# A change to a kernel

A Trainium2 kernel in raw Bass. Each change is traced through the code before it is run; then its result is given, and at the end why.

## The reference

~~~python
import numpy as np
import jax
import jax.numpy as jnp
def _softmax(x, axis=-1):
    return jax.nn.softmax(x, axis=axis)
def _gelu(x):
    return jax.nn.gelu(x, approximate=True)
def _silu(x):
    return jax.nn.silu(x)
def _sigmoid(x):
    return jax.nn.sigmoid(x)
def _layernorm(x, axis=-1, eps=1e-05):
    m = jnp.mean(x, axis=axis, keepdims=True)
    v = jnp.var(x, axis=axis, keepdims=True)
    return (x - m) / jnp.sqrt(v + eps)
def _scatter_add(tgt, idx, src, axis=0):
    return tgt.at[idx].add(src)
def _segment_sum(src, seg, n):
    return jax.ops.segment_sum(src, seg, n)
kernel_name = 'mk_adj_resnorm_d1_adj_r2_d9d0b1'
def setup_inputs(seed: int=0):
    np.random.seed(seed)
    _w = jnp.asarray
    def _rec_inputs():
        import jax
        import jax.numpy as jnp
        _gk = jax.random.key(seed)
        x = -0.0005207 + 1.001 * jax.random.normal(jax.random.fold_in(_gk, 1), (8192, 128), jnp.float32)
        _a = jax.random.bernoulli(jax.random.fold_in(_gk, 2), 0.000488281, (8192, 8192))
        _a = jnp.logical_or(_a, jnp.swapaxes(_a, -1, -2))
        _a = jnp.logical_or(_a, jnp.eye(8192, dtype=bool))
        _af = _a.astype(jnp.float32)
        adj = _af
        return (x, adj)
    x, adj = _rec_inputs()
    def _L0_gnn_setup():
        import jax, jax.numpy as jnp
        import numpy as np
        NEG_INF = -9000000000000000.0
        NEG_SLOPE = 0.2
        key = jax.random.key(seed)
        k1, k2, k3, k4 = jax.random.split(key, 4)
        N, d_in, d_out = (4096, 128, 128)
        x = jax.random.normal(k1, (N, d_in), dtype=jnp.float32)
        adj = jax.random.randint(k2, (N, N), 0, 2).astype(jnp.float32)
        W = jax.random.normal(k3, (d_in, d_out), dtype=jnp.float32) * (1.0 / np.sqrt(d_in))
        a = jax.random.normal(k4, (2 * d_out,), dtype=jnp.float32) * (1.0 / np.sqrt(2 * d_out))
        return {'x': x, 'adj': adj, 'W': W, 'a': a}
    _L0_gnn_all = _L0_gnn_setup()
    _L0_gnn_in = {k: v for k, v in _L0_gnn_all.items() if k in ('W', 'a')}
    del _L0_gnn_all
    return {'x': x, 'adj': adj, 'L0_gnn_W': _L0_gnn_in['W'], 'L0_gnn_a': _L0_gnn_in['a']}
def reference(x, adj, L0_gnn_W, L0_gnn_a):
    import jax
    import jax.numpy as jnp
    def _L0_gnn_ref(x, adj, W, a):
        import jax, jax.numpy as jnp
        import numpy as np
        NEG_INF = -9000000000000000.0
        NEG_SLOPE = 0.2
        d_out = W.shape[1]
        Wh = x @ W
        e_src = Wh @ a[:d_out]
        e_dst = Wh @ a[d_out:]
        e = jax.nn.leaky_relu(e_src[:, None] + e_dst[None, :], NEG_SLOPE)
        N = Wh.shape[0]
        mask = (adj > 0) | jnp.eye(N, dtype=bool)
        e = jnp.where(mask, e, NEG_INF)
        alpha = jax.nn.softmax(e, axis=1)
        h = alpha @ Wh
        return h
    x = _layernorm(x + _L0_gnn_ref(x, adj, L0_gnn_W, L0_gnn_a), axis=-1)
    return x
_drawn_inputs = setup_inputs
def setup_inputs(seed=0):
    import zlib
    import numpy as np
    out = dict(_drawn_inputs(seed))
    spreads = {}
    factors = {}
    for name, (base, spread) in spreads.items():
        noise = np.random.default_rng([zlib.crc32(name.encode()), seed]).standard_normal(out[name].shape)
        drawn = base * np.exp(spread * noise) if base else spread * noise
        out[name] = jnp.asarray(drawn.astype(out[name].dtype))
    for name, factor in factors.items():
        out[name] = (out[name] * factor).astype(out[name].dtype)
    return out
~~~

## The kernel

This version passes the check below. Parts that the changes do not touch are left out, as marked.

~~~python
import concourse.bass as bass
from concourse import mybir
from contextlib import ExitStack
def gat_resnorm_kernel(nc: bass.Bass, x_dram: bass.AP, adj_dram: bass.AP, w_dram: bass.AP, a_dram: bass.AP,
                       out_dram: bass.AP):
    fp32 = mybir.dt.float32
    i32 = mybir.dt.int32
    u32 = mybir.dt.uint32
    u8 = mybir.dt.uint8
    ALU = mybir.AluOpType
    ACT = mybir.ActivationFunctionType
    AX = mybir.AxisListType
    P = 128
    N, D = x_dram.shape
    SLOPE = 0.2
    EPS = 1e-5
    RT = N // P
    Q = 4
    H = 2
    S = P // Q
    K = 4
    TB = H * K
    BR = TB * P
    NB = N // BR
    GR = K * P
    LU = 2
    UNITS = H // LU
# ... lines 28 to 34 stand in the diff
    MT = 2
    PR = 10
    TR = 2
# ... lines 38 to 49 stand in the diff
    TINY = 1e-30
# ... lines 51 to 56 stand in the diff
    adj_tile_rows = adj_dram.rearrange("(n b h r k) j -> r n b h k j", **nodes)
    out_tile_rows = out_dram.rearrange("(n b h r k) d -> r n b h k d", **nodes)
    def quadrant(b):
        return slice(b * S, (b + 1) * S)
    ctx = ExitStack()
    with ctx:
        def sb(name, shape, dt):
            return ctx.enter_context(nc.sbuf_tensor(name, shape, dt))
        def sem(name):
            return ctx.enter_context(nc.semaphore(name))
        adj_sb = sb("adj_sb", [P, AR, K * Q, CQ], fp32)
        mask_sb = sb("mask_sb", [P, MB, LU, GR * K], u8)
        mask_t = sb("mask_t", [P, MT, GR], u32)
        rho = sb("rho", [P, 2, GR], fp32)
        whv = sb("whv", [P, RT, DS], fp32)
        pt = sb("pt", [P, PR, GR], fp32)
        x_sb = sb("x_sb", [P, NG, K, D], fp32)
# ... lines 74 to 77 left out
        ident = sb("ident", [P, P], fp32)
        turn = sb("turn", [P, D + 1], fp32)
        w_sb = sb("w_sb", [P, D], fp32)
# ... lines 81 to 98 stand in the diff
        den = sb("den", [P, K], fp32)
        rden = sb("rden", [P, K], fp32)
        stats = sb("stats", [P, K, 6], fp32)
# ... lines 102 to 118 left out
        w_mean = sb("w_mean", [P, 2], fp32)
        w_sq = sb("w_sq", [P, D], fp32)
# ... lines 121 to 127 stand in the diff
        t_row = adj_sb[:, row_slots:2 * row_slots, :, :].rearrange("p s m c -> p (s m c)")
        w_x = whv.rearrange("p t d -> p (t d)")[:, 0:N].rearrange("p (k d) -> p k d", d=D)
        mask_bytes = [mask_t[:, k, :].bitcast(u8).rearrange("p (i k) -> p i k", k=K) for k in range(MT)]
        eye_bytes = eye[:, :, :].bitcast(u8).rearrange("p k (i l) -> p k i l", l=K)
        acc = [ctx.enter_context(nc.psum_tensor(f"acc{p}", [P, GR], fp32)) for p in range(2)]
        turned = ctx.enter_context(nc.psum_tensor("turned", [P, 2, GR], fp32))
# ... lines 134 to 156 stand in the diff
        eye_ready = sem("eye_ready")
        turn_ready = sem("turn_ready")
# ... lines 159 to 173 stand in the diff
        shift_ready = sem("shift_ready")
        s_psum = sem("s_psum")
        row_ready = sem("row_ready")
        above_ready = sem("above_ready")
# ... lines 178 to 189 stand in the diff
        rho_rows_ready = sem("rho_rows_ready")
        rho_out = sem("rho_out")
        rho_in = [sem(f"rho_in{k}") for k in range(2)]
        mask_half_ready = sem("mask_half_ready")
        mask_ready = sem("mask_ready")
        mask_t_ready = sem("mask_t_ready")
# ... lines 196 to 233 left out
        SLOTS = NG * NC
        MASKS = SLOTS * UNITS
        TILES = NG * RT
        O_ALL = 16 * Q * (NG - 1)
        O_LAST = 16 * Q * 2
# ... lines 239 to 243 left out
            return range((p - NG + 1) * K // 2, (p - NG + 2) * K // 2)
        def span_of(p):
# ... lines 246 to 266 stand in the diff
                            o_sb[quadrant(b), :, :].rearrange("p k d -> p (k d)")[:, columns]).then_inc(o_last, 16)
# ... lines 268 to 284 stand in the diff
            sp.wait_ge(o_ready, NG)
            for b in range(Q):
# ... lines 287 to 290 left out
            with sp.If(is_wide > 0):
                sp.wait_ge(o_out, O_ALL)
                sp.wait_ge(o_last, O_LAST)
                sp.dma_start(w_x, x_dram.rearrange("(k p) d -> p k d", p=P)).then_inc(w_x_in, 16)
# ... lines 295 to 302 left out
                with sp.Fori(0, NB) as n:
                    for a in range(TB):
# ... lines 305 to 310 left out
                        for b in range(Q):
                            sp.dma_start(out_tile_rows[:, bass.ds(n, 1), b, h, k, :],
                                         w_o[quadrant(b), :]).then_inc(w_out, 16)
                sp.wait_ge(w_out, 16 * Q * RT)
# ... lines 315 to 317 left out
        def _(pool):
            nc.gpsimd.memset(ident[:, :], 0.0).then_inc(zeroed, 1)
# ... lines 320 to 342 stand in the diff
            def spread_rho(g):
                if g >= 2:
                    pool.wait_ge(pt_ready, (g - 1) * RT)
                pool.dma_start(rho[:, g % 2, :],
                               rho_dram[g * K:(g + 1) * K, :].rearrange("a i -> (a i)").unsqueeze(0)
                               .broadcast_to([P, GR])).then_inc(rho_in[g % 2], 16)
            def store(g):
                pool.wait_ge(o_ready, g + 1)
                for b in range(Q):
                    pool.dma_start(out_rows[g // H, g % H, b],
                                   o_sb[quadrant(b), :, :].rearrange("p k d -> p (k d)")).then_inc(o_out, 16)
            spread_rho(1)
            for g in range(NG - 1):
                if g + 2 < NG:
                    spread_rho(g + 2)
# ... lines 358 to 368 stand in the diff
                        act.wait_ge(mask_ready, (s - AR + 1) * UNITS)
# ... lines 370 to 420 stand in the diff
                    act.wait_ge(turned_ready, g)
                nc.scalar.copy(ht[:, :], acc[g % 2][:, :]).then_inc(ht_ready, 1)
            def take_last_sums(half):
                if half == 0:
# ... lines 425 to 429 left out
                nc.scalar.copy(ht[:, columns], last_ps[half][:, columns]).then_inc(ht_ready, 1)
            def std_of(p):
                act.wait_ge(var_ready, p + 1)
                nc.scalar.activation(std[:, span_of(p)], mv[:, span_of(p), 1], ACT.Sqrt,
                                     bias=eps_sb[:, :]).then_inc(std_ready, 1)
            def normalise(p, tiles):
                act.wait_ge(rstd_ready, min(p + 1, NG))
                if p > 0:
                    act.wait_ge(o_out, 16 * Q * group_of(p))
                for a in tiles:
# ... lines 440 to 451 stand in the diff
                                         scale=-(1.0 - SLOPE)).then_inc(rhocol_ready, 1)
                elif g > 0 and c == 3:
                    take_sums(g - 1)
                elif g > 0 and c == 4:
                    std_of(g - 1)
                elif g > 0 and c == 6:
                    normalise(g - 1, range(K))
                elif g == LOOK and c == 7:
                    act.wait_ge(wide_ready, 1)
# ... lines 461 to 469 left out
            with act.If(is_wide > 0):
                with act.Fori(0, RT) as r:
                    act.wait_ge(w_scores, r + 1)
                    nc.scalar.activation(e_row, e_row, ACT.Exp, bias=w_max[:, 2:3], accum_out=w_den[:, 0:1])
                    nc.scalar.activation(w_exp[:, :], w_self[:, 1:2], ACT.Exp, bias=w_max[:, 2:3]).then_inc(w_nums, 1)
                    for k in range(RT):
                        act.wait_ge(w_tr, r * RT + (k + 1))
                        if k >= PR:
                            act.wait_ge(w_mult, r * RT + (k - PR + 1))
                        nc.scalar.copy(pt[:, k % PR, 0:P], tr[k % TR][:, 0:P]).then_inc(w_copied, 1)
                    act.wait_ge(w_pxt_psum, r + 1)
                    nc.scalar.copy(w_pxt[:, :], tr[0][:, 0:P]).then_inc(w_pxt_ready, 1)
                    act.wait_ge(w_var_ready, r + 1)
                    nc.scalar.activation(w_std[:, 0:1], w_var[:, :], ACT.Sqrt, scale=1.0 / D,
                                         bias=eps_sb[:, :]).then_inc(w_std_ready, 1)
        @block.vector
        def _(dve):
# ... lines 487 to 503 stand in the diff
                last = nc.vector.tensor_copy(eye_bytes[:, k, :, k], ident[:, :])
            last.then_inc(eye_ready, 1)
# ... lines 506 to 555 stand in the diff
                    dve.wait_ge(pt_ready, (w - MT + 1) * K)
                nc.vector.transpose(mask_t[:, w % MT, :], mask_sb[:, m % MB, l, :].bitcast(u32)
                                    ).then_inc(mask_t_ready, 1)
                if g == c * H + h:
                    dve.wait_ge(mask_t_ready, w + 1)
# ... lines 561 to 564 left out
            def numerators(n):
                g, t, w, k = n // RT, n % RT, n // K, n % K
                if k == 0:
                    dve.wait_ge(mask_t_ready, w + 1)
                    if g == w // H % NC * H + w % H:
                        dve.wait_ge(diag_ready, g + 1)
# ... lines 571 to 583 stand in the diff
            def clear_denominators(p):
                tiles = tiles_of(p)
                dve.wait_ge(turned_ready, p + 1)
                nc.vector.tensor_scalar(den[:, span_of(p)].rearrange("p (b u) -> p b u", u=2),
                                        turned_tiles[:, tiles[0] // 2:(tiles[-1] + 1) // 2, :, D], TINY, None,
# ... lines 589 to 592 left out
            def add_residual(p):
# ... lines 594 to 597 left out
                for a in tiles_of(p):
                    last = nc.vector.scalar_tensor_tensor(out=y[:, a, :], in0=turned_tiles[:, a // 2, a % 2, 0:D],
# ... lines 600 to 602 left out
            def row_stats(p):
                dve.wait_ge(y_ready, p + 1)
                for a in tiles_of(p):
                    last = nc.vector.bn_stats(stats[:, a, :], y[:, a, :])
                last.then_inc(stats_ready, 1)
            def row_variances(p):
                dve.wait_ge(stats_ready, p + 1)
                for a in tiles_of(p):
                    last = nc.vector.bn_aggr(mv[:, a, :], stats[:, a, :])
                last.then_inc(var_ready, 1)
# ... lines 613 to 615 left out
            def shifts(p):
                dve.wait_ge(inv_ready, p + 1)
                dve.wait_ge(var_ready, p + 1)
                nc.vector.scalar_tensor_tensor(out=shift[:, span_of(p)], in0=mv[:, span_of(p), 0], scalar=-1.0,
                                               in1=rstd[:, span_of(p)], op0=ALU.mult, op1=ALU.mult
                                               ).then_inc(rstd_ready, 1)
            transpose_mask(0)
            for n in range(TILES):
                numerators(n)
                if n % K == 0 and n // K + 1 < SLOTS * H:
# ... lines 626 to 650 stand in the diff
                    invert_denominators(g - 1)
                elif g > 0 and t == 22:
                    add_residual(g - 1)
                elif g > 0 and t == 23:
                    row_stats(g - 1)
                elif g > 0 and t == 24:
# ... lines 657 to 661 left out
                elif g == LOOK and t == 40:
                    dve.wait_ge(wide_ready, 1)
# ... lines 664 to 733 left out
            with dve.If(is_wide > 0):
# ... lines 735 to 737 left out
                with dve.Fori(0, NB) as n:
                    for h in range(H):
# ... lines 740 to 742 left out
                        tiles = t_row_tiles[:, bass.ds(n, 1), h, :, :, :].rearrange("p n k b r -> p (n k) b r")
                        nc.vector.tensor_copy(tiles, wide_ps.rearrange("p (k b r) -> p k b r", k=K, b=Q)
                                              ).then_inc(w_trow_ready, 1)
                        dve.wait_ge(w_trow_ready, n * H + (h + 1))
# ... lines 747 to 751 left out
        def _(pe):
            def idle_turns(count):
                for _ in range(count):
                    nc.tensor.transpose(wh_ps[WH - 1][:, 0, 0:P], ident[:, :], ident[:, :])
            def transpose_x(t):
                wait_x(pe, t)
                if t >= TR:
                    pe.wait_ge(xt_ready, t - TR + 1)
                for k in range(K):
                    last = nc.tensor.transpose(tr[t % TR][:, k * P:(k + 1) * P], x_sb[:, t, k, :], ident[:, :])
# ... lines 762 to 800 stand in the diff
                    pe.wait_ge(row_ready, 1)
                elif t == 0:
                    pe.wait_ge(ht_ready, g - 1)
                pe.wait_ge(pt_ready, n + 1)
                nc.tensor.matmul(acc[g % 2][:, :], whv[:, t, 0:D], pt[:, n % PR, :],
                                 start=t == 0, stop=t == RT - 1).then_inc(pt_used, 1)
            def aggregate_half(n, half):
# ... lines 808 to 812 left out
                last = nc.tensor.matmul(last_ps[half][:, columns], whv[:, t, 0:D], pt[:, n % PR, columns],
                                        start=t == 0, stop=t == RT - 1)
                if half == 1:
                    last.then_inc(pt_used, 1)
                elif t == RT - 1:
                    last.then_inc(half_summed, 1)
            def turn_sums(p):
                g = group_of(p)
                if g > 0:
# ... lines 822 to 828 stand in the diff
                                            turn[:, :], start=True, stop=True)
                last.then_inc(turned_ready, 1)
            for n in range(TILES - LAST):
                if n < TILES - RT:
                    aggregate(n)
# ... lines 834 to 848 stand in the diff
                    pe.wait_ge(wide_ready, 1)
                    is_wide = pe.value_load(wide[0:1, 0:1], min_val=0, max_val=1)
# ... lines 851 to 857 left out
            with pe.If(is_wide > 0):
                with pe.Fori(0, NB * H) as c:
                    pe.wait_ge(w_tnext_ready, c + 1)
                    for k in range(K):
                        last = nc.tensor.transpose(wide_ps[:, k * P:(k + 1) * P],
# ... lines 863 to 902 left out
~~~

## The check

Each version is built for the chip and then run in the instruction-level simulator with its race detector on. The run must end, and the outputs must be finite and agree with the reference within bounds. A version can fail by a data race, a semaphore race, a deadlock, NaN or inf, wrong values, a read of memory that it has not written, or a refusal by the build. The simulator fills memory that was never written with NaN and refuses most reads of bytes that still belong to an earlier tile.

## Change 1, to the kernel above

~~~diff
--- before.py
+++ after.py
@@ -28,7 +28,7 @@
     NG = N // GR
     NC = NB
     CQ = BR // Q
-    DS = D + 2
+    DS = D
     FD = D - 1
     AR = 4
     MB = 3
@@ -38,12 +38,10 @@
     XT = 4
     WB = 2
     NX = RT // K
-    FIRST = RT // WB
-    VC = 4
-    EARLY = 48
-    ES = EARLY // K
-    PRODUCTS = NX - ES
-    HELD = 15
+    FIRST = 5
+    SPREAD = 2
+    MARGIN = 8.0
+    HALVES = 4
     LAST = 8
     HALF = GR // 2
     RANGE = 40.0
@@ -51,6 +49,7 @@
     LOW = -1e30
     MASK_SCALE = 2.0 ** -23
     nodes = dict(b=Q, h=H, r=S, k=K)
+    x_rows = x_dram.rearrange("(n b h r k) d -> n h b r (k d)", **nodes)
     x_pairs = x_dram.rearrange("(n b u h r k) d -> n u b r h (k d)", b=Q, u=H // 2, h=2, r=S, k=K)
     out_rows = out_dram.rearrange("(n b h r k) d -> n h b r (k d)", **nodes)
     adj_rows = adj_dram.rearrange("(n b h rk) j -> n h rk b j", b=Q, h=H, rk=P)
@@ -81,18 +80,19 @@
         w_ext = sb("w_ext", [P, D + 1], fp32)
         a_row = sb("a_row", [P, 2, D], fp32)
         wa_prod = sb("wa_prod", [P, 2, D], fp32)
-        wa_row = sb("wa_row", [P, D], fp32)
         w_mid = sb("w_mid", [P, 1], fp32)
         st = sb("st", [P, 2, RT], fp32)
         q = sb("q", [P, RT], fp32)
-        v = sb("v", [P, RT], fp32)
         above = sb("above", [P, RT], fp32)
         rho_col = sb("rho_col", [P, P], fp32)
         rho_rows = sb("rho_rows", [RT, P], fp32)
         tmax_p = sb("tmax_p", [P, 1], fp32)
         tmax = sb("tmax", [P, 1], fp32)
-        tneg_p = sb("tneg_p", [P, 1], fp32)
-        tneg = sb("tneg", [P, 1], fp32)
+        top = sb("top", [P, 1], fp32)
+        ends = sb("ends", [P, 2], fp32)
+        off = sb("off", [P, 2], fp32)
+        off_p = sb("off_p", [P, 1], fp32)
+        off_all = sb("off_all", [P, 1], fp32)
         wide = sb("wide", [P, 1], i32)
         shift8 = sb("shift8", [P, 1], fp32)
         shift2 = sb("shift2", [P, 1], fp32)
@@ -121,7 +121,6 @@
         w_var = sb("w_var", [P, 1], fp32)
         w_std = sb("w_std", [P, 2], fp32)
         xt = [ht[:, :], y.rearrange("p k d -> p (k d)"), o_sb.rearrange("p k d -> p (k d)"), rho[:, 1, :]]
-        products = [pt[:, PR - PRODUCTS + k, :].rearrange("p (k d) -> p k d", k=K) for k in range(PRODUCTS)]
         x_rows_sb = x_sb.rearrange("p (n h) k d -> p n (h k) d", h=H)
         row_slots = N // (K * Q * CQ)
         e_row = adj_sb[:, 0:row_slots, :, :].rearrange("p s m c -> p (s m c)")
@@ -134,23 +133,24 @@
         proj = ctx.enter_context(nc.psum_tensor("proj", [P, 4, GR], fp32))
         turned_tiles = turned.rearrange("p b (u c) -> p b u c", u=2)
         tr = [proj[:, k, :] for k in range(TR)]
+        wh_steps = [t.rearrange("p b (w c) -> p (b w) c", w=WB) for t in (proj[:, 2:4, :], turned[:, :, :])]
         wh_ps = [t.rearrange("p (w c) -> p w c", w=WB)[:, :, 0:D + 1]
                  for t in (proj[:, 2, :], proj[:, 3, :], turned[:, 0, :], turned[:, 1, :])]
         WH = len(wh_ps)
-        wa_ps = acc[0][:, 0:D]
         tmax_ps = acc[0][:, D:D + P]
         s_ps = acc[1][:, :]
         rho_t_ps = tr[0]
-        tneg_ps = tr[1][:, 0:P]
+        off_ps = tr[1][:, 0:P]
         wide_ps = proj[:, 2, :]
         last_ps = [acc[(NG - 1) % 2], proj[:, 2, :]]
         rho_dram = nc.dram_tensor("rho_dram", (RT, P), fp32, kind="Internal").ap()
-        x_in = [sem(f"x_in{u}") for u in range(NX // 2)]
+        x_in = [sem(f"x_in{t}") for t in range(2)]
+        x_pair_in = [sem(f"x_pair_in{u}") for u in range(NX // 2)]
         x_pool_in = [sem(f"x_pool_in{u}") for u in range(NX // 2)]
         w_in = sem("w_in")
         a_in = sem("a_in")
         adj_in = [sem(f"adj_in{k}") for k in range(AR)]
-        adj_unit_in = [sem(f"adj_unit_in{k}") for k in range(UNITS)]
+        adj_half_in = [sem(f"adj_half_in{l}") for l in range(LU)]
         zeroed = sem("zeroed")
         ident_ready = sem("ident_ready")
         eye_zeroed = sem("eye_zeroed")
@@ -159,15 +159,11 @@
         consts_ready = sem("consts_ready")
         wmid_step = sem("wmid_step")
         wext_ready = sem("wext_ready")
-        wa_psum = sem("wa_psum")
-        wa_row_ready = sem("wa_row_ready")
         xt_psum = sem("xt_psum")
         xt_ready = sem("xt_ready")
         wh_psum = sem("wh_psum")
         wh_taken = sem("wh_taken")
-        products_ready = sem("products_ready")
-        t_late_ready = sem("t_late_ready")
-        st_ready = sem("st_ready")
+        scores_ready = sem("scores_ready")
         tmaxp_ready = sem("tmaxp_ready")
         tmax_spread = sem("tmax_spread")
         tmax_ready = sem("tmax_ready")
@@ -178,12 +174,11 @@
         rhocol_ready = sem("rhocol_ready")
         v_ready = sem("v_ready")
         q_ready = sem("q_ready")
-        ones_ready = sem("ones_ready")
-        whv_ready = sem("whv_ready")
-        tneg_step = sem("tneg_step")
-        tnegp_ready = sem("tnegp_ready")
-        tneg_spread = sem("tneg_spread")
-        tneg_ready = sem("tneg_ready")
+        ends_ready = sem("ends_ready")
+        off_step = sem("off_step")
+        offp_ready = sem("offp_ready")
+        off_spread = sem("off_spread")
+        off_ready = sem("off_ready")
         wide_ready = sem("wide_ready")
         rho_first = sem("rho_first")
         rho_t_psum = sem("rho_t_psum")
@@ -246,21 +241,26 @@
             return slice(tiles_of(p)[0], tiles_of(p)[-1] + 1)
         def group_of(p):
             return min(p, NG - 1)
-        def load_x(queue, u, b, landed):
+        def load_x(queue, t, b):
+            queue.dma_start(x_sb[quadrant(b), t, :, :].rearrange("p k d -> p (k d)"),
+                            x_rows[t // H, t % H, b]).then_inc(x_in[t], 16)
+        def load_x_pair(queue, u, b, landed):
             queue.dma_start(x_sb[quadrant(b), 2 * u:2 * u + 2, :, :].rearrange("p h k d -> p h (k d)"),
                             x_pairs[2 * u // H, 2 * u % H // 2, b]).then_inc(landed, 16)
         def wait_x(engine, t):
-            engine.wait_ge(x_in[t // 2], 16 * (Q - 1))
-            engine.wait_ge(x_pool_in[t // 2], 16)
+            if t < 2:
+                engine.wait_ge(x_in[t], 16 * Q)
+            else:
+                engine.wait_ge(x_pair_in[t // 2], 16 * 2)
+                engine.wait_ge(x_pool_in[t // 2], 16 * 2)
         def adj_piece(s, b, first, count):
             n, h, c = s // NC // H, s // NC % H, s % NC
             return adj_rows[n, h, :, :, c * BR + b * CQ + first:c * BR + b * CQ + first + count]
         def load_adj(queue, s, b):
             queue.dma_start(adj_sb[quadrant(b), s % AR, :, :], adj_piece(s, b, 0, CQ)).then_inc(adj_in[s % AR], 16)
-        def load_adj_unit(queue, k, b):
-            width = LU * P
-            queue.dma_start(adj_sb[quadrant(b), 0, :, k * width:(k + 1) * width], adj_piece(0, b, k * width, width)
-                            ).then_inc(adj_unit_in[k], 16)
+        def load_adj_half(queue, l, b):
+            queue.dma_start(adj_sb[quadrant(b), 0, :, l * P:(l + 1) * P], adj_piece(0, b, l * P, P)
+                            ).then_inc(adj_half_in[l], 16)
         def store_last(queue, p, b):
             columns = slice((p - NG + 1) * HALF, (p - NG + 2) * HALF)
             queue.dma_start(out_rows[NB - 1, H - 1, b, :, columns],
@@ -268,17 +268,29 @@
         block = ctx.enter_context(nc.Block())
         @block.sync
         def _(sp):
-            for u in range(NX // 2):
-                for b in range(2):
-                    load_x(nc.sync, u, b, x_in[u])
-            for k in range(UNITS):
-                for b in range(2):
-                    load_adj_unit(nc.sync, k, b)
+            for t in range(2):
+                for b in range(Q):
+                    load_x(nc.sync, t, b)
+            for b in range(2):
+                load_adj_half(nc.sync, 0, b)
+            for b in range(2):
+                load_x_pair(nc.sync, 1, b, x_pair_in[1])
+            for b in range(2):
+                load_adj_half(nc.sync, 1, b)
+            for b in range(2):
+                load_x_pair(nc.sync, 2, b, x_pair_in[2])
             for s in range(1, SLOTS):
                 if s >= AR:
                     sp.wait_ge(mask_ready, (s - AR + 1) * UNITS)
                 for b in range(2):
                     load_adj(nc.sync, s, b)
+                if s < AR:
+                    for b in range(2):
+                        load_x_pair(nc.sync, s + 2, b, x_pair_in[s + 2])
+                    if s == AR - 1:
+                        for u in range(AR + 2, NX // 2):
+                            for b in range(2):
+                                load_x_pair(nc.sync, u, b, x_pair_in[u])
                 if s == (LOOK + 1) * NC:
                     sp.wait_ge(wide_ready, 1)
                     is_wide = sp.value_load(wide[0:1, 0:1], min_val=0, max_val=1)
@@ -320,23 +332,14 @@
             pool.wait_ge(zeroed, 1)
             nc.gpsimd.affine_select(out=ident[:, :], in_=ident[:, :], compare_op=ALU.not_equal, fill=1.0, base=0,
                                     pattern=[[-1, P]], channel_multiplier=1).then_inc(ident_ready, 1)
-            for u in range(NX // 2):
-                load_x(nc.gpsimd, u, 3, x_pool_in[u])
+            for u in range(1, 3):
+                for b in range(2, Q):
+                    load_x_pair(nc.gpsimd, u, b, x_pool_in[u])
             nc.gpsimd.memset(eye[:, :, :], 0).then_inc(eye_zeroed, 1)
-            pool.wait_ge(wa_row_ready, 1)
-            for k in range(PRODUCTS):
-                wait_x(pool, ES + k)
-                nc.gpsimd.tensor_tensor(products[k], x_sb[:, ES + k, :, :],
-                                        wa_row[:, :].unsqueeze(1).broadcast_to([P, K, D]),
-                                        ALU.mult).then_inc(products_ready, 1)
-            pool.wait_ge(ones_ready, 1)
-            pool.wait_ge(v_ready, 1)
-            for k in range(0, RT, VC):
-                if k == EARLY:
-                    pool.wait_ge(ones_ready, 2)
-                piece = whv[:, k:k + VC, 0:D]
-                nc.gpsimd.tensor_tensor(piece, piece, v[:, k:k + VC].unsqueeze(2).broadcast_to([P, VC, D]),
-                                        ALU.mult).then_inc(whv_ready, 1)
+            for u in range(3, NX // 2):
+                pool.wait_ge(xt_ready, 2 * u - 4)
+                for b in range(2, Q):
+                    load_x_pair(nc.gpsimd, u, b, x_pool_in[u])
             pool.wait_ge(rho_rows_ready, 1)
             pool.dma_start(rho_dram, rho_rows[:, :]).then_inc(rho_out, 16)
             pool.wait_ge(rho_out, 16)
@@ -358,11 +361,11 @@
                 store(g)
         @block.scalar
         def _(act):
+            act.dma_start(w_sb[:, :], w_dram).then_inc(w_in, 16)
             act.dma_start(a_row.rearrange("p k d -> p (k d)"), a_dram.unsqueeze(0).broadcast_to([P, 2 * D])
                           ).then_inc(a_in, 16)
-            act.dma_start(w_sb[:, :], w_dram).then_inc(w_in, 16)
-            for u in range(NX // 2):
-                load_x(nc.scalar, u, 2, x_in[u])
+            for b in range(2, Q):
+                load_adj_half(nc.scalar, 0, b)
             def load_next(s, quadrants=range(2, Q)):
                 if s < SLOTS:
                     if s >= AR:
@@ -370,51 +373,65 @@
                     for b in quadrants:
                         load_adj(nc.scalar, s, b)
             def mask(m):
-                s, k = m // UNITS, m % UNITS
-                if s == 0:
-                    act.wait_ge(adj_unit_in[k], 16 * Q)
-                else:
-                    act.wait_ge(adj_in[s % AR], 16 * Q * (s // AR + (s % AR > 0)))
+                act.wait_ge(adj_in[m % AR], 16 * Q * (m // AR + (m % AR > 0)))
                 if m >= MB:
                     act.wait_ge(mask_t_ready, (m - MB + 1) * LU)
-                bits = adj_sb[:, s % AR, :, k * LU * P:(k + 1) * LU * P].bitcast(i32
-                                                                                ).rearrange("p m (l w) -> p m l w", l=LU)
+                bits = adj_sb[:, m % AR, :, :].bitcast(i32).rearrange("p m (l w) -> p m l w", l=LU)
                 words = mask_sb[:, m % MB, :, :].rearrange("p l (m w) -> p m l w", w=P)
                 nc.scalar.activation(words, bits, ACT.Relu, scale=MASK_SCALE).then_inc(mask_ready, 1)
-            def mask_half(half):
-                act.wait_ge(adj_unit_in[0], 16 * Q)
-                bits = adj_sb[:, 0, :, half * P:(half + 1) * P].bitcast(i32)
-                words = mask_sb[:, 0, half, :].rearrange("p (m w) -> p m w", w=P)
+            def mask_half(w):
+                m, l = w // LU, w % LU
+                if m == 0:
+                    act.wait_ge(adj_half_in[l], 16 * Q)
+                else:
+                    act.wait_ge(adj_in[m % AR], 16 * Q)
+                if m >= MB:
+                    act.wait_ge(mask_t_ready, (m - MB + 1) * LU)
+                bits = adj_sb[:, m % AR, :, l * P:(l + 1) * P].bitcast(i32)
+                words = mask_sb[:, m % MB, l, :].rearrange("p (m w) -> p m w", w=P)
                 nc.scalar.activation(words, bits, ACT.Relu, scale=MASK_SCALE
-                                     ).then_inc(mask_half_ready if half == 0 else mask_ready, 1)
+                                     ).then_inc(mask_half_ready if l == 0 else mask_ready, 1)
             def copy_x(t):
                 act.wait_ge(xt_psum, t + 1)
                 if t >= XT:
                     act.wait_ge(wh_psum, (t - XT + 1) * (K // WB))
                 nc.scalar.copy(xt[t % XT], tr[t % TR]).then_inc(xt_ready, 1)
+            def scores(t):
+                act.wait_ge(scores_ready, t + 1)
+                act.wait_ge(shift_ready, 1)
+                tiles = slice(t * K, (t + 1) * K)
+                nc.scalar.activation(whv[:, tiles, FD], st[:, 0, tiles], ACT.Exp, bias=shift2[:, :],
+                                     scale=SLOPE).then_inc(v_ready, 1)
+                nc.scalar.activation(q[:, tiles], st[:, 0, tiles], ACT.Exp, bias=shift8[:, :],
+                                     scale=1.0 - SLOPE).then_inc(q_ready, 1)
+            copy_x(0)
+            copy_x(1)
+            copy_x(2)
             for b in range(2, Q):
-                load_adj_unit(nc.scalar, 0, b)
-            for t in range(HELD - 1):
-                copy_x(t)
-                if t == 6 or t == 7:
-                    load_next(1, range(t - 4, t - 3))
-                elif t == 11:
-                    mask_half(0)
-                elif t == 12:
-                    load_next(2)
-            act.wait_ge(shift_ready, 1)
-            nc.scalar.activation(v[:, :], st[:, 0, :], ACT.Exp, bias=shift2[:, :], scale=SLOPE).then_inc(v_ready, 1)
-            nc.scalar.activation(q[:, :], st[:, 0, :], ACT.Exp, bias=shift8[:, :],
-                                 scale=1.0 - SLOPE).then_inc(q_ready, 1)
+                load_adj_half(nc.scalar, 1, b)
+            scores(0)
+            load_next(1)
+            copy_x(3)
             act.wait_ge(row_ready, 1)
             nc.scalar.activation(rho[:, 0, :], rho[:, 0, :], ACT.Exp, scale=-(1.0 - SLOPE)).then_inc(rho_first, 1)
-            copy_x(HELD - 1)
+            mask_half(0)
+            scores(1)
+            copy_x(4)
+            scores(2)
+            load_next(2)
+            copy_x(5)
+            scores(3)
             mask_half(1)
-            mask(1)
-            load_next(3)
-            for t in range(HELD, NX):
-                copy_x(t)
-            load_next(4)
+            scores(4)
+            for t in range(FIRST, NX):
+                k = t - FIRST
+                if k % 2 == 0 and k // 2 + LU < HALVES * LU:
+                    mask_half(k // 2 + LU)
+                if t + 1 < NX:
+                    copy_x(t + 1)
+                scores(t)
+                if k in (3, 5, 7, 9):
+                    load_next(3 + (k - 3) // 2)
             def take_sums(g):
                 act.wait_ge(pt_used, (g + 1) * RT)
                 if g > 0:
@@ -440,12 +457,11 @@
                     last = nc.scalar.activation(o_sb[:, a, :], y[:, a, :], ACT.Identity, bias=shift[:, a:a + 1],
                                                 scale=rstd[:, a:a + 1])
                 last.then_inc(o_ready, 1)
-            for m in range(2, MASKS):
+            for m in range(HALVES, MASKS):
                 mask(m)
-                if m % UNITS == UNITS - 1:
-                    load_next(m // UNITS + AR - 1)
-                g, c = m // (NC * UNITS), m % (NC * UNITS)
-                if m == 4:
+                load_next(m + AR - 1)
+                g, c = m // NC, m % NC
+                if m == HALVES:
                     act.wait_ge(above_ready, 1)
                     act.wait_ge(consts_ready, 1)
                     nc.scalar.activation(rho_col[:, 0:RT], above[:, :], ACT.Exp,
@@ -487,17 +503,17 @@
             nc.vector.memset(rho_col[:, RT:P], 0.0)
             nc.vector.memset(eps_sb[:, :], EPS).then_inc(consts_ready, 1)
             dve.wait_ge(w_in, 16)
-            dve.wait_ge(a_in, 16)
-            for k in range(2):
-                nc.vector.tensor_tensor_reduce(out=wa_prod[:, k, :], in0=w_sb[:, :], in1=a_row[:, 1 - k, :], scale=1.0,
-                                               scalar=0.0, op0=ALU.mult, op1=ALU.add,
-                                               accum_out=w_ext[:, FD + k:FD + k + 1]).then_inc(wext_ready, 1)
             nc.vector.reduce_sum(w_mid[:, :], w_sb[:, :], AX.X).then_inc(wmid_step, 1)
             dve.wait_ge(wmid_step, 1)
             nc.vector.tensor_scalar(w_mid[:, :], w_mid[:, :], 1.0 / D, None, ALU.mult).then_inc(wmid_step, 1)
             dve.wait_ge(wmid_step, 2)
             nc.vector.tensor_scalar(w_ext[:, 0:FD], w_sb[:, 0:FD], w_mid[:, :], None,
                                     ALU.subtract).then_inc(wext_ready, 1)
+            dve.wait_ge(a_in, 16)
+            for k in range(2):
+                nc.vector.tensor_tensor_reduce(out=wa_prod[:, k, :], in0=w_sb[:, :], in1=a_row[:, 1 - k, :], scale=1.0,
+                                               scalar=0.0, op0=ALU.mult, op1=ALU.add,
+                                               accum_out=w_ext[:, FD + k:FD + k + 1]).then_inc(wext_ready, 1)
             dve.wait_ge(eye_zeroed, 1)
             dve.wait_ge(ident_ready, 1)
             for k in range(K):
@@ -506,50 +522,49 @@
             nc.vector.tensor_copy(turn[:, 0:FD], ident[:, 0:FD])
             nc.vector.tensor_scalar(turn[:, FD:D], ident[:, FD:D], 1.0, None, ALU.subtract)
             nc.vector.tensor_copy(turn[:, D:D + 1], ident[:, FD:D]).then_inc(turn_ready, 1)
-            dve.wait_ge(wa_psum, 1)
-            nc.vector.tensor_copy(wa_row[:, :], wa_ps).then_inc(wa_row_ready, 1)
+            def keep_scores(t):
+                dve.wait_ge(wh_psum, t + 1)
+                nc.vector.tensor_copy(st[:, :, t * K:(t + 1) * K].rearrange("p c k -> p k c"),
+                                      wh_steps[t % 2][:, :, FD:FD + 2]).then_inc(scores_ready, 1)
             def take_projection(t):
-                for k in range(t * (K // WB), (t + 1) * (K // WB)):
-                    dve.wait_ge(wh_psum, k + 1)
-                    nc.vector.tensor_copy(whv[:, k * WB:(k + 1) * WB, 0:D + 1], wh_ps[k % WH]).then_inc(wh_taken, 1)
-            def sum_products(k):
-                dve.wait_ge(products_ready, k + 1)
-                nc.vector.tensor_reduce(st[:, 0, EARLY + k * K:EARLY + (k + 1) * K], products[k], AX.X,
-                                        ALU.add).then_inc(t_late_ready, 1)
-            for t in range(ES):
-                take_projection(t)
-                if ES - 1 - PRODUCTS <= t < ES - 1:
-                    sum_products(t - (ES - 1 - PRODUCTS))
-            dve.wait_ge(wh_taken, EARLY // WB)
-            nc.vector.tensor_copy(st[:, 0, 0:EARLY], whv[:, 0:EARLY, FD]).then_inc(st_ready, 1)
-            dve.wait_ge(st_ready, 1)
-            dve.wait_ge(t_late_ready, PRODUCTS)
-            nc.vector.reduce_max(tmax_p[:, :], st[:, 0, :], AX.X).then_inc(tmaxp_ready, 1)
-            nc.vector.memset(whv[:, 0:EARLY, FD:D], 1.0).then_inc(ones_ready, 1)
+                tiles = slice(t * K, (t + 1) * K)
+                dve.wait_ge(v_ready, t + 1)
+                nc.vector.tensor_tensor(whv[:, tiles, 0:FD], wh_steps[t % 2][:, :, 0:FD],
+                                        whv[:, tiles, FD:D].broadcast_to([P, K, FD]), ALU.mult).then_inc(wh_taken, 1)
+            keep_scores(0)
+            dve.wait_ge(scores_ready, 1)
+            nc.vector.reduce_max(tmax_p[:, :], st[:, 0, 0:K], AX.X).then_inc(tmaxp_ready, 1)
             dve.wait_ge(tmax_spread, 1)
             nc.vector.reduce_max(tmax[:, :], tmax_ps, AX.X).then_inc(tmax_ready, 1)
             dve.wait_ge(tmax_ready, 1)
-            nc.vector.tensor_scalar(shift8[:, :], tmax[:, :], -(1.0 - SLOPE), None, ALU.mult)
-            nc.vector.tensor_scalar(shift2[:, :], tmax[:, :], -SLOPE, None, ALU.mult).then_inc(shift_ready, 1)
+            nc.vector.tensor_scalar(shift2[:, :], tmax[:, :], MARGIN, -SLOPE, ALU.add, ALU.mult)
+            nc.vector.tensor_scalar(shift8[:, :], tmax[:, :], MARGIN, -(1.0 - SLOPE), ALU.add, ALU.mult)
+            nc.vector.tensor_scalar(top[:, :], tmax[:, :], MARGIN, None, ALU.add).then_inc(shift_ready, 1)
+            take_projection(0)
+            dve.wait_ge(shift_ready, 1)
             dve.wait_ge(s_psum, 1)
-            nc.vector.tensor_scalar(rho[:, 0, :], s_ps, tmax[:, :], 0.0, ALU.add, ALU.max).then_inc(row_ready, 1)
-            take_projection(ES)
+            nc.vector.tensor_scalar(rho[:, 0, :], s_ps, top[:, :], 0.0, ALU.add, ALU.max).then_inc(row_ready, 1)
+            keep_scores(1)
+            take_projection(1)
+            keep_scores(2)
             def scores_of_rows():
-                dve.wait_ge(wh_taken, FIRST)
-                nc.vector.tensor_copy(st[:, 1, :], whv[:, :, D]).then_inc(st_ready, 1)
-                nc.vector.memset(whv[:, EARLY:RT, FD:D], 1.0).then_inc(ones_ready, 1)
-                dve.wait_ge(st_ready, 2)
-                nc.vector.tensor_scalar(above[:, :], st[:, 1, :], tmax[:, :], 0.0,
+                dve.wait_ge(scores_ready, NX)
+                nc.vector.tensor_scalar(above[:, :], st[:, 1, :], top[:, :], 0.0,
                                         ALU.add, ALU.max).then_inc(above_ready, 1)
             def span_of_t():
-                nc.vector.tensor_reduce(tneg_p[:, :], st[:, 0, :], AX.X, ALU.min).then_inc(tneg_step, 1)
-                dve.wait_ge(tneg_step, 1)
-                nc.vector.tensor_scalar(tneg_p[:, :], tneg_p[:, :], -1.0, None, ALU.mult).then_inc(tnegp_ready, 1)
+                nc.vector.reduce_max(ends[:, 0:1], st[:, 0, :], AX.X)
+                nc.vector.tensor_reduce(ends[:, 1:2], st[:, 0, :], AX.X, ALU.min).then_inc(ends_ready, 1)
+                dve.wait_ge(ends_ready, 1)
+                nc.vector.tensor_scalar(off[:, 0:1], ends[:, 0:1], top[:, :], RANGE, ALU.subtract, ALU.add)
+                nc.vector.tensor_scalar(off[:, 1:2], ends[:, 1:2], top[:, :], -1.0, ALU.subtract, ALU.mult
+                                        ).then_inc(off_step, 1)
+                dve.wait_ge(off_step, 1)
+                nc.vector.reduce_max(off_p[:, :], off[:, :], AX.X).then_inc(offp_ready, 1)
             def transpose_mask(w):
                 g, c, h = w // (NC * H), w // H % NC, w % H
                 m, l = w // LU, w % LU
-                if w == 0:
-                    dve.wait_ge(mask_half_ready, 1)
+                if m < HALVES and l == 0:
+                    dve.wait_ge(mask_half_ready, m + 1)
                 else:
                     dve.wait_ge(mask_ready, m + 1)
                 if w >= MT:
@@ -571,13 +586,12 @@
                 if t == 0:
                     if g == 0:
                         dve.wait_ge(rho_first, 1)
-                        dve.wait_ge(q_ready, 1)
                     else:
                         dve.wait_ge(rho_in[g % 2], 16 * ((g + 1) // 2 if g % 2 else g // 2))
+                if g == 0 and k == 0:
+                    dve.wait_ge(q_ready, t // K + 1)
                 if n >= PR:
                     dve.wait_ge(pt_used, n - PR + 1)
-                elif n == PR - PRODUCTS:
-                    dve.wait_ge(t_late_ready, PRODUCTS)
                 nc.vector.scalar_tensor_tensor(out=pt[:, n % PR, :], in0=rho[:, g % 2, :], scalar=q[:, t:t + 1],
                                                in1=mask_bytes[w % MT][:, :, k], op0=ALU.max, op1=ALU.min
                                                ).then_inc(pt_ready, 1)
@@ -626,25 +640,31 @@
                     transpose_mask(n // K + 1)
                 g, t = n // RT, n % RT
                 if g == 0 and t == 0:
-                    take_projection(ES + 1)
+                    take_projection(2)
+                    keep_scores(3)
+                elif g == 0 and t == 1:
+                    take_projection(3)
+                    keep_scores(4)
                 elif g == 0 and t == 2:
-                    take_projection(ES + 2)
-                elif g == 0 and t == 10:
-                    take_projection(ES + 3)
-                elif g == 0 and t == 11:
+                    take_projection(4)
+                    keep_scores(FIRST)
+                elif g == 0 and t % SPREAD == 1 and FIRST + (t - 3) // SPREAD < NX:
+                    take_projection(FIRST + (t - 3) // SPREAD)
+                elif g == 0 and t % SPREAD == 0 and FIRST + (t - 2) // SPREAD < NX:
+                    keep_scores(FIRST + (t - 2) // SPREAD)
+                elif g == 0 and t == 28:
                     scores_of_rows()
-                elif g == 0 and t == 14:
+                elif g == 0 and t == 30:
                     span_of_t()
-                elif g == 0 and t == 34:
+                elif g == 0 and t == 44:
                     dve.wait_ge(rho_t_psum, 1)
                     nc.vector.tensor_copy(rho_rows[:, :], rho_t_ps[0:RT, 0:P]).then_inc(rho_rows_ready, 1)
-                elif g == 0 and t == 35:
-                    dve.wait_ge(tneg_spread, 1)
-                    nc.vector.reduce_max(tneg[:, :], tneg_ps, AX.X).then_inc(tneg_ready, 1)
+                elif g == 0 and t == 45:
+                    dve.wait_ge(off_spread, 1)
+                    nc.vector.reduce_max(off_all[:, :], off_ps, AX.X).then_inc(off_ready, 1)
                 elif g == 1 and t == 2:
-                    dve.wait_ge(tneg_ready, 1)
-                    nc.vector.tensor_scalar(wide[:, :], tneg[:, :], tmax[:, :], RANGE,
-                                            ALU.add, ALU.is_ge).then_inc(wide_ready, 1)
+                    dve.wait_ge(off_ready, 1)
+                    nc.vector.tensor_scalar(wide[:, :], off_all[:, :], RANGE, None, ALU.is_ge).then_inc(wide_ready, 1)
                 elif g > 0 and t == 20:
                     clear_denominators(g - 1)
                 elif g > 0 and t == 21:
@@ -762,39 +782,31 @@
                 last.then_inc(xt_psum, 1)
             def project_x(t):
                 pe.wait_ge(xt_ready, t + 1)
+                if t >= 2:
+                    pe.wait_ge(wh_taken, t - 1)
                 for k in range(K):
-                    w = (t * K + k) // WB
-                    if w >= WH and k % WB == 0:
-                        pe.wait_ge(wh_taken, w - WH + 1)
-                    last = nc.tensor.matmul(wh_ps[w % WH][:, k % WB, :], xt[t % XT][:, k * P:(k + 1) * P],
+                    last = nc.tensor.matmul(wh_steps[t % 2][:, k, 0:D + 1], xt[t % XT][:, k * P:(k + 1) * P],
                                             w_ext[:, :], start=True, stop=True)
-                    if k % WB == WB - 1:
-                        last.then_inc(wh_psum, 1)
-            def spread_scores():
-                pe.wait_ge(xt_ready, 1)
-                nc.tensor.matmul(s_ps, w_ext[:, D:D + 1].broadcast_to([P, P]), xt[0],
-                                 start=True, stop=True).then_inc(s_psum, 1)
+                last.then_inc(wh_psum, 1)
             pe.wait_ge(ident_ready, 1)
-            idle_turns(14)
+            idle_turns(10)
             transpose_x(0)
-            pe.wait_ge(wext_ready, 2)
-            nc.tensor.transpose(wa_ps, w_ext[:, FD:D].broadcast_to([P, P]), ident[:, :]).then_inc(wa_psum, 1)
+            transpose_x(1)
             pe.wait_ge(wext_ready, 3)
-            for t in range(HELD):
-                if t + 1 < NX:
-                    transpose_x(t + 1)
-                if t == 0:
-                    spread_scores()
-                elif t == ES + 1:
-                    pe.wait_ge(wa_row_ready, 1)
-                    pe.wait_ge(tmaxp_ready, 1)
-                    nc.tensor.transpose(tmax_ps, tmax_p[:, :].broadcast_to([P, P]), ident[:, :]
-                                        ).then_inc(tmax_spread, 1)
+            project_x(0)
+            transpose_x(2)
+            pe.wait_ge(tmaxp_ready, 1)
+            nc.tensor.transpose(tmax_ps, tmax_p[:, :].broadcast_to([P, P]), ident[:, :]).then_inc(tmax_spread, 1)
+            nc.tensor.matmul(s_ps, w_ext[:, D:D + 1].broadcast_to([P, P]), xt[0],
+                             start=True, stop=True).then_inc(s_psum, 1)
+            project_x(1)
+            for t in range(2, FIRST):
+                transpose_x(t + 1)
                 project_x(t)
             def aggregate(n):
                 g, t = n // RT, n % RT
-                if g == 0 and t % VC == 0:
-                    pe.wait_ge(whv_ready, t // VC + 1)
+                if g == 0 and t % K == 0:
+                    pe.wait_ge(wh_taken, t // K + 1)
                 if t == 0 and g == 0:
                     pe.wait_ge(tmax_ready, 1)
                 elif t == 0 and g == 1:
@@ -822,7 +834,7 @@
                     pe.wait_ge(y_ready, g)
                 else:
                     pe.wait_ge(turn_ready, 1)
-                    pe.wait_ge(wh_taken, FIRST)
+                    pe.wait_ge(wh_taken, NX)
                 pe.wait_ge(ht_ready, p + 1)
                 for a in tiles_of(p):
                     last = nc.tensor.matmul(turned_tiles[:, a // 2, a % 2, 0:D + 1], ht[:, a * P:(a + 1) * P],
@@ -834,15 +846,16 @@
                 else:
                     aggregate_half(n, 0)
                     aggregate_half(n, 1)
-                if n == 4:
-                    project_x(HELD)
-                elif n == 26:
+                if n % SPREAD == 1 and FIRST + n // SPREAD < NX:
+                    if FIRST + n // SPREAD + 1 < NX:
+                        transpose_x(FIRST + n // SPREAD + 1)
+                    project_x(FIRST + n // SPREAD)
+                elif n == 38:
                     pe.wait_ge(rhocol_ready, 1)
-                    pe.wait_ge(xt_ready, NX)
                     nc.tensor.transpose(rho_t_ps[:, 0:P], rho_col[:, :], ident[:, :]).then_inc(rho_t_psum, 1)
-                    pe.wait_ge(tnegp_ready, 1)
-                    nc.tensor.transpose(tneg_ps, tneg_p[:, :].broadcast_to([P, P]), ident[:, :]
-                                        ).then_inc(tneg_spread, 1)
+                    pe.wait_ge(offp_ready, 1)
+                    nc.tensor.transpose(off_ps, off_p[:, :].broadcast_to([P, P]), ident[:, :]
+                                        ).then_inc(off_spread, 1)
                 elif n // RT > 0 and n % RT == 8:
                     turn_sums(n // RT - 1)
                 elif n == LOOK * RT:
~~~

### Trace

Step 1. Hunks in order.
- Constants: `DS = D`, `FIRST = 5`, `SPREAD = 2`, `HALVES = 4`, `MARGIN = 8.0`; `WB = 2` and `XT = 4` stay. `x_rows` added.
- SBUF: `wa_row`, `v`, `tneg*` go; `top`, `ends`, `off`, `off_p`, `off_all` come. `products` in `pt` goes.
- PSUM: `wh_steps` views `proj[:, 2:4]` and `turned` as four 256-column cells each; `off_ps` is in `tr[1]`.
- Semaphores: `x_in` of two, `x_pair_in`, `adj_half_in`, `scores_ready`, `ends_ready`, `off_*`.
- sync and gpsimd: new load order; gpsimd multiplications removed.
- scalar: `mask`, `mask_half`, `scores`, new prologue; `copy_x` is an unchanged context block.
- vector: `keep_scores`, `take_projection`, margin shifts, offsets, new schedule.
- tensor: `project_x` increments once per step; new interleave with `aggregate`.

Step 2. Sizes. N = 8192, RT = 64, NG = NX = 16, NC = 8, CQ = 256, UNITS = 1. `whv` has 64 x 128 = 8192 floats per partition, and `w_x` takes `[:, 0:N]`, exactly the whole. Each `wh_steps` entry is [128, 4, 256], two cells to a 2 KiB bank. A 129-column output from cell start 0 or 256 stays inside one bank.

Step 3. x loads. Does every wait match its increments? `x_in[0]` and `x_in[1]` get four DMAs of 16 from sync, and `16 * Q` is 64. Pairs u = 1 and 2 are loaded directly; s = 1, 2, 3 load u = 3, 4, 5; s = 3 also loads 6 and 7. That gives 32 on `x_pair_in[u]`, with 32 more on `x_pool_in[u]`. Both are awaited in full, so the counts agree.

Step 4. adjacency. Slot 0 uses `adj_half_in[l]`: two DMAs from sync, two from scalar, 64. `mask_half` for m = 1..3 waits `adj_in[m] >= 64`. In `mask`, m = 4 waits 64 on `adj_in[0]` and m = 5 waits 128 on `adj_in[1]`, since slot 0's first load bypassed it. `mask_half_ready` reaches m + 1 after the first half of m, as `transpose_mask` expects.

Step 5. w_ext. `wext_ready` gets one increment after the centred columns and two after the products; the tensor engine waits for 3. The vector queue is strict FIFO, so all three writes are covered.

Step 6. Start of the pipeline. Tensor: transposes 0 and 1, project 0, transpose 2 (`xt_ready >= 1`), then `tmaxp_ready`. Vector: `keep_scores(0)` needs `wh_psum >= 1`, then `tmax_p`. Spread, `tmax`, shifts and `top` follow. Scalar: `copy_x(0..2)`, then `scores(0)` waits `scores_ready >= 1` and `shift_ready >= 1`. No cycle here.

Step 7. Is column FD of `whv` written before it is read? `scores(t)` writes it and increments `v_ready`; `take_projection(t)` begins with `dve.wait_ge(v_ready, t + 1)`. One input is in PSUM and the other in SBUF, which respects the limit of one PSUM tensor input per vector instruction.

Step 8. Reuse of `wh_steps[t % 2]`. `project_x(t)` waits `wh_taken >= t - 1`, meaning `take_projection(t - 2)` is finished. The score columns were read before it: `keep_scores` leads through `scores_ready` and `v_ready` into `take_projection`. No bank is shared unsynchronised.

Step 9. Reuse of `xt[t % XT]`. The guard is `act.wait_ge(wh_psum, (t - XT + 1) * (K // WB))`, with K // WB = 2. Formerly `project_x` incremented `wh_psum` inside the k loop at `k % WB == WB - 1`, twice a step. That condition is removed and `last.then_inc(wh_psum, 1)` sits after the loop, once a step. `keep_scores` waits `t + 1`, matching one a step. Does the doubled target in `copy_x` still come true?
- copy_x(4): needs 2, projections 0 and 1.
- copy_x(5): needs 4, projections 0 to 3.
- copy_x(6): needs 6, projections 0 to 5.
- copy_x(7): needs 8, projections 0 to 7.

`project_x(7)` itself begins with `pe.wait_ge(xt_ready, 8)`, whose eighth increment is `copy_x(7)`. The two wait on each other.

Step 10. Is the point reached? project_x(2) needs `wh_taken >= 1` and xt_ready 3; copy_x(4) gets transpose 4 and count 2. project_x(3) needs `wh_taken >= 2`, then transpose 5 lets copy_x(5) run with count 4. project_x(4) needs `wh_taken >= 3`, from `take_projection(2)` after numerator 0. `scores(2)` precedes it on scalar and is supplied by `keep_scores(2)`. At n = 1 the tensor engine does transpose 6 and project_x(5), which needs `wh_taken >= 4`, from `take_projection(3)` after numerator 1 and `scores(3)`. `wh_psum` becomes 6 and copy_x(6) runs. `scores(5)` is supplied by `keep_scores(5)` at t = 2.

Step 11. In the scalar loop at t = 6, `copy_x(7)` waits for 8. Tensor at n = 3: transpose 7 (xt_ready 6), project_x(6) (xt_ready 7, `wh_taken >= 5`, given at t = 2); `wh_psum` = 7. At n = 5: transpose 8 needs xt_ready 7, which holds; then project_x(7) needs 8 against 7. Scalar holds at 7 < 8. The gpsimd loader also stays at u = 6, awaiting xt_ready 8. No printed line adds to `wh_psum` elsewhere. The cycle does not depend on timing.

Step 12. Remaining places. `acc[0]` is overwritten by aggregation only after `tmax_ready`. `aggregate` waits `wh_taken >= t // K + 1` before reading a step's tiles. `off` takes max(t) - top + 40 and top - min(t), compared with 40, which is consistent. `rho[:, 1]` serves as `xt[3]`; its last projection is due at n = 21, before the `rho_rows` chain at t = 44. None of these fails earlier.

Step 13. The early steps show no race or unwritten read before the stall. The mismatch between one increment a step and a target of two a step is certain on every schedule, at `copy_x(7)`. The forecast is a hang: scalar on `wh_psum >= 8`, tensor on `xt_ready >= 8`.

Verdict before the run: it deadlocks (chance of passing: 3 in 100).

### Result

The version deadlocked.

~~~text
DeadlockException: Deadlock detected!
simulate(): machine quiescent with 32 timeline(s) still parked — deadlock:
  core 0 I-1054: parked on SemWait { wait: SyncWait { sync_type: semaphore, id: 138, ant_name: Some("scores_ready"), wait_mode: sem_ge_imm, wait_value: Some(4), wait_reg: None }, receive_overhead_ns: 4 }
  core 0 I-2473: parked on SemWait { wait: SyncWait { sync_type: semaphore, id: 162, ant_name: Some("mask_ready"), wait_mode: sem_ge_imm, wait_value: Some(1), wait_reg: None }, receive_overhead_ns: 7 }
  core 0 I-7143: parked on SemWait { wait: SyncWait { sync_type: semaphore, id: 137, ant_name: Some("wh_taken"), wait_mode: sem_ge_imm, wait_value: Some(3), wait_reg: None }, receive_overhead_ns: 29 }
[cut]
~~~

## Trying a fix

Scalar waits in `scores(3)` for `scores_ready` 4, vector for `mask_ready` 1, and tensor in `project_x(4)` for `wh_taken` 3; the message is cut after these. At n = 0 vector calls `transpose_mask(1)`, which needs `mask_half(1)`, before `take_projection(2)` and `keep_scores(3)`. The new scalar prologue places `scores(3)` before `mask_half(1)`, so scalar and vector wait on each other, and tensor waits behind vector. Placing `mask_half(1)` first suffices; it needs only `adj_half_in[1]`, whose four loads are already queued. Moving vector calls would disturb the intended schedule. Steps 9 to 11 found another mismatch, which this stall hides: `copy_x` scales its `wh_psum` target by `K // WB`, though `project_x` now increments once. That target must be `t - XT + 1`.

~~~diff
--- before.py
+++ after.py
@@ -395,5 +395,5 @@
                 act.wait_ge(xt_psum, t + 1)
                 if t >= XT:
-                    act.wait_ge(wh_psum, (t - XT + 1) * (K // WB))
+                    act.wait_ge(wh_psum, t - XT + 1)
                 nc.scalar.copy(xt[t % XT], tr[t % TR]).then_inc(xt_ready, 1)
             def scores(t):
@@ -421,6 +421,6 @@
             load_next(2)
             copy_x(5)
+            mask_half(1)
             scores(3)
-            mask_half(1)
             scores(4)
             for t in range(FIRST, NX):
~~~

`mask_half(1)` now runs without needing `keep_scores(3)`, and later mask halves precede the scores that vector places behind their transposes. The smaller target still covers projection t - 4. For `copy_x(4)` it no longer covers the `s_ps` matmul that reads `xt[0]`, but scalar has already waited for `row_ready`, which follows `s_psum`. The counts appear to close through step 15. The remaining risk is a later hidden race or a mismatch in left-out lines. Chance of passing: 79 in 100.

The patched version passed the check.

The pass confirms that both hunks together remove the deadlock; neither was run alone, nor was the patched version run on a chip. The patch cures both faults and keeps the change. It gives up `scores(3)` ahead of `mask_half(1)`, so `scores(3)` now also waits for `adj_half_in[1]`. "That target must be" is too strong: two increments a step with matching waits also fit. Issuing `keep_scores(3)` before `transpose_mask(1)` would mend the first fault too.

## Why change 1 failed

The rule comes from the code: a deadlock is certain where the increment that each of two waits lacks lies behind the other wait in an in-order queue. The passing kernel also called `transpose_mask(1)` after `numerators(0)`, but its `mask_half(1)` followed `copy_x(HELD - 1)`, whose count of 22 covers steps 0 to 10, and vector took steps 0 to 12 before `transpose_mask(0)`. By the Trainium skill's PSUM page, vector and scalar queues are strict FIFO, so a chip would hang too (not run).

The trace in hindsight. The outcome was reached by a wrong first cause. Step 9 found a real later deadlock, 8 wanted against 7, which the patched version lacks; this run never reaches it. Step 10 decided the miss: "from `take_projection(2)` after numerator 0" omits `transpose_mask(1)` between them. Its "At n = 1 the tensor engine does transpose 6 and project_x(5)" is false: tensor stops in `project_x(4)`. Step 10's "`wh_psum` becomes 6 and copy_x(6) runs" and Step 11's "`wh_psum` = 7" and "Scalar holds at 7 < 8" are never reached; the count stays at 4. Step 13's "certain on every schedule, at `copy_x(7)`" is false: scalar stops in `scores(3)`. Its forecast of scalar on `wh_psum >= 8` and tensor on `xt_ready >= 8` is false too. Step 4 checked mask counts but not their place in the queue. The result settles that `copy_x(5)` passed; the later cycle was not run by itself.

To carry over. When a change interleaves formerly separate phases on several in-order queues, walk every queue call by call, including unchanged calls between the changed ones, and check that each wait's producer is not behind it, either directly or through waits on other queues. When increments per step change, recompute every target on that semaphore.
